# A change to a kernel

A Trainium2 kernel in raw Bass. Each change is traced through the code before it is run; then its result is given, and at the end why.

## The inputs

From the reference program:

~~~python
kernel_name = 'mk_seq_postln_d1_jaxref_r4_1978d0'
~~~

The reference program's inputs, by name, type and shape:

~~~text
L0_attn_x: float32 [4, 1024, 256]
L0_attn_Wq: float32 [256, 256]
L0_attn_Wk: float32 [256, 256]
L0_attn_Wv: float32 [256, 256]
L0_attn_Wfc: float32 [256, 256]
L0_ffn_router_weight: float32 [32, 256]
L0_ffn_router_bias: float32 [32]
L0_ffn_gate_w: float32 [32, 128, 256]
L0_ffn_up_w: float32 [32, 128, 256]
L0_ffn_down_w: float32 [32, 256, 128]
L0_ffn_shared_gate_w: float32 [256, 256]
L0_ffn_shared_up_w: float32 [256, 256]
L0_ffn_shared_down_w: float32 [256, 256]
~~~

## The kernel

This version passes the check below. Parts that the changes do not touch are left out, as marked.

~~~python
from contextlib import ExitStack
import concourse.bass as bass
from concourse import mybir
F32 = mybir.dt.float32
BF16 = mybir.dt.bfloat16
U32 = mybir.dt.uint32
I32 = mybir.dt.int32
ALU = mybir.AluOpType
ACT = mybir.ActivationFunctionType
AX = mybir.AxisListType.X
P = 128
NTOK, DM = 4096, 256
NT = NTOK // P
KC = DM // P
NH = 16
HD = DM // NH
NE, EI = 32, 128
TOPK, NGROUP = 4, 4
GSZ = NE // NGROUP
SHI = 256
SCALE = 2.5
EPS = 1e-5
CT = 512
CH = NTOK // CT
TPC = CT // P
SLOT = 8
GRP = CT // SLOT
QB, KB = 2, 4
HALF = 2
# ... lines 30 to 38 stand in the diff
assert NE == 1 << EBITS
SLOTS = 2 * P
PADS = SLOTS + SLOTS // QUAD
REGION = NTOK + P
XROWS = NE * REGION + QUAD * P
NOWHERE = 1 << 18
# ... lines 45 to 50 stand in the diff
    q_slots = nc.dram_tensor("q_slots", [CH, SLOT, DM, GRP], F32).ap()
    k_slots = nc.dram_tensor("k_slots", [CH, SLOT, DM, GRP], F32).ap()
    v_slots = nc.dram_tensor("v_slots", [CH, SLOT, DM, GRP], F32).ap()
    o_slots = nc.dram_tensor("o_slots", [CH, SLOT, DM, GRP], F32).ap()
    with ExitStack() as ctx:
# ... lines 56 to 61 left out
        def over(tensor, at, *shape):
            size = 1
            for n in shape:
                size *= n
            part = tensor[:, at:at + size]
            if len(shape) == 2:
                return part.rearrange("p (a b) -> p a b", a=shape[0])
            if len(shape) == 3:
                return part.rearrange("p (a b c) -> p a b c", a=shape[0], b=shape[1])
            return part
        wqkv_sb = sb("wqkv_sb", [P, KC, 3 * DM])
        wfc_sb = sb("wfc_sb", [P, KC, DM])
        wr_sb = sb("wr_sb", [P, KC, NE])
        bias_sb = sb("bias_sb", [P, NE])
        wsgu_sb = sb("wsgu_sb", [P, KC, 2 * SHI])
        wsd_sb = sb("wsd_sb", [P, SHI // P, DM])
        wgu_sb = sb("wgu_sb", [P, NE * KC * 2 * EI])
        wd_sb = sb("wd_sb", [P, NE * DM])
        prod = sb("prod", [P, 25 * DM])
        ident = sb("ident", [P, P])
# ... lines 82 to 91 left out
        t2_mask = sb("t2_mask", [P, 2])
# ... lines 93 to 95 left out
        PTx = over(wgu_sb, 10240, HALF, 4 * SUP, 2 * NH)
        soft = over(wgu_sb, 12288, HALF, 512)
        expd = over(wgu_sb, 13312, HALF, 512)
        PT = over(wgu_sb, 14336, HALF, 512)
        O_sb = over(wgu_sb, 15360, HD * GRP)
        xT_sb = [over(wd_sb, i * 1024, KC, CT) for i in range(2)]
        QT = over(wd_sb, 2048, KC, CT)
        KT = over(wd_sb, 3072, KC, CT)
        VT = over(wd_sb, 4096, KC, CT)
        OT = [over(wd_sb, 5120 + i * 1024, KC, CT) for i in range(2)]
# ... lines 106 to 113 stand in the diff
        psum_row = sb("psum_row", [P, HALF, 4 * SUP])
        prec = sb("prec", [P, HALF, 4 * SUP])
        stats = sb("stats", [P, TPC, 6])
        mvt = sb("mvt", [P, TPC, 2])
# ... lines 118 to 123 stand in the diff
        sig = sb("sig", [P, TPC, NE])
# ... lines 125 to 163 left out
        before = sb("before", [1, SLOTS // QUAD], U32)
# ... lines 165 to 173 left out
        ws = [over(prod, 8 * DM + 4 * ROW + 8 * P + i * 2 * KC * 2 * EI, 2, KC * 2 * EI) for i in range(2)]
        zt = [over(wgu_sb, i * TPC * TOPK * DM, TPC * TOPK, DM).rearrange("p (t k) c -> p t k c", k=TOPK)
# ... lines 176 to 182 stand in the diff
        y_ready res_ready st mvs veps_ready rstd_ready x1_ready
        x1T_ps x1T_copied logits_ready eneg_ready gu_ready th_ready gth_ready hs_ready sd_ready sx_ready
# ... lines 185 to 189 left out
        S = {name: sem(name) for name in SEMS}
# ... lines 191 to 197 left out
        NSMALL = 5 * 16
        NCONST = 13
# ... lines 200 to 214 left out
        def fill_padding(eng, first, last, filled):
            with eng.Fori(first, last) as e:
                row = eng.value_load(tab[0:1, bass.ds(e + PADS, 1)], min_val=0, max_val=XROWS - P)
# ... lines 218 to 223 stand in the diff
                if n >= 2:
                    sp.wait_ge(S["proj_ready"], 6 * (n - 1))
                sp.dma_start(xT_sb[n % 2][:, :, :], xT[n * P:(n + 1) * P, :].rearrange("p (k t) -> p k t", k=KC))\
                    .then_inc(xT_loaded[n % 2], 16)
            def load_x(n):
                if n >= 2:
                    sp.wait_ge(S["res_ready"], 2 * (n - 1))
                sp.dma_start(x_sb[n % 2][:, :, :],
                             x[n * CT:(n + 1) * CT, :].rearrange("(k p) c -> p k c", p=P))\
                    .then_inc(x_loaded[n % 2], 16)
            def write_slots(dram, tensor, n, done, landed):
                sp.wait_ge(S["evac"], 6 * n + done)
                for hh in range(KC):
                    sp.dma_start(slot_rows(dram, n)[hh * P:(hh + 1) * P],
                                 tensor[:, hh, :].rearrange("p (t g) -> p t g", t=SLOT))\
                        .then_inc(landed, 16)
            def write_v(n):
                sp.wait_ge(S["evac"], 6 * n + 6)
                for hh in range(KC):
                    for t in range(2):
                        sp.dma_start(v_slots[n].rearrange("(c t) r g -> t r c g", t=2)[t, hh * P:(hh + 1) * P],
                                     VT[:, hh, t * 256:(t + 1) * 256].rearrange("p (c g) -> p c g", c=4))\
                            .then_inc(S["v_wr"], 16)
            def read_q(n):
                sp.wait_ge(S["q_wr"], 32 * (n + 1))
                if n:
                    sp.wait_ge(S["s_ready"], 2 * n)
                rows = q_slots[n].rearrange("t (d h) g -> (t d) (h g)", d=HD)
                for half in range(QB):
                    sp.dma_start(Q2[half * 64:(half + 1) * 64, half * 1024:(half + 1) * 1024],
                                 rows[half * 64:(half + 1) * 64, :]).then_inc(S["q_rd"], 16)
            def read_k(n):
                sp.wait_ge(S["k_wr"], 32 * (n + 1))
                rows = k_slots[n].rearrange("t (d h) g -> (t d) (h g)", d=HD)
                for t in range(SLOT):
                    sp.dma_start(K2[t * HD:(t + 1) * HD, (t % KB) * 1024:(t % KB + 1) * 1024],
                                 rows[t * HD:(t + 1) * HD, :]).then_inc(S["k_rd"], 16)
            def read_v(n):
                sp.wait_ge(S["v_wr"], 64 * (n + 1))
                if n:
                    sp.wait_ge(S["o_ready"], 2 * n)
                rows = v_slots[n].rearrange("t (j d) g -> (t j) (d g)", d=HD)
                for c in range(KB):
                    sp.dma_start(V2[c * 32:(c + 1) * 32, c * 1024:(c + 1) * 1024],
                                 rows[c * 32:(c + 1) * 32, :]).then_inc(S["v_rd"], 16)
            def write_o(n):
                sp.wait_ge(S["o_copied"], 2 * (n + 1))
                sp.dma_start(o_slots[n].rearrange("t (h d) g -> (t h) (d g)", d=HD), O_sb).then_inc(S["o_wr"], 16)
            def read_o(n):
                sp.wait_ge(S["o_wr"], 16 * (n + 1))
                if n >= 2:
                    sp.wait_ge(S["y_ready"], 2 * (n - 1))
                for hh in range(KC):
                    sp.dma_start(OT[n % 2][:, hh, :].rearrange("p (t g) -> p t g", t=SLOT),
                                 slot_rows(o_slots, n)[hh * P:(hh + 1) * P]).then_inc(S["o_rd"], 16)
            load_xT(0)
            sp.dma_start(wqkv_sb[:, :, :], wqkv).then_inc(S["qkv_w"], 16)
            load_xT(1)
            for dst, src in ((wfc_sb[:, :, :], wfc), (wr_sb[:, :, :], wr), (wsgu_sb[:, :, :], wsgu),
# ... lines 283 to 318 stand in the diff
            fill_padding(sp, FILL_ACT, FILL_SP, S["filled_sp"])
            for i in range(TPC):
                sp.wait_ge(scattered[i], 16 * TOPK * CH)
            sp.wait_ge(S["filled_act"], 16 * FILL_ACT)
            sp.wait_ge(S["filled_sp"], 16 * (FILL_SP - FILL_ACT))
            sp.wait_ge(S["filled_pool"], 16 * (NE - FILL_SP))
# ... lines 325 to 349 left out
        def _(pool):
# ... lines 351 to 369 left out
            pool.affine_select(out=ident[:, :], in_=ident[:, :], compare_op=ALU.is_equal, fill=0.0,
                               base=0, pattern=[[-1, P]], channel_multiplier=1).then_inc(S["consts"], 1)
            pool.affine_select(out=before_b[:, :], in_=before_b[:, :], compare_op=ALU.is_gt, fill=0.0,
                               base=0, pattern=[[1, P]], channel_multiplier=-1).then_inc(S["consts"], 1)
            pool.iota(pad_rows[:, ID:ID + 1], [[0, 1]], base=NOWHERE, channel_multiplier=1,
                      allow_small_or_imprecise_dtypes=True).then_inc(S["consts"], 1)
            pool.memset(ranks_sb[:, TPC, :], 0.0).then_inc(S["consts"], 1)
            assert NCONST == 13
            pool.wait_ge(S["masks"], 4)
# ... lines 379 to 392 stand in the diff
                    pool.wait_ge(S["staged"], TPC * e + i + 1)
                    for k in range(TOPK):
                        pool.indirect_dma_start(
# ... lines 396 to 410 stand in the diff
                wait_apart(pool, S["ids_ready"], pair * 2 + par + 1)
                wait_apart(pool, S["cy_copied"], pair * 2 + par + 1)
# ... lines 413 to 435 left out
        def _(act):
            act.wait_ge(S["consts"], NCONST)
# ... lines 438 to 469 stand in the diff
                    act.wait_ge(S["o_ready"], 2 * p + hf + 1)
                    if p and hf == 0:
                        act.wait_ge(S["o_wr"], 16 * p)
                    to = O_sb.rearrange("p (d c f i) -> p f i c d", d=HD, c=4, f=HALF)
# ... lines 474 to 508 stand in the diff
            def copy_xT(n, par):
# ... lines 510 to 512 left out
                act.activation(xtT[par][:, :], banks[2][:, :], ACT.Copy).then_inc(S["cX_copied"], 1)
            def copy_y(n, par, old):
# ... lines 515 to 518 left out
                for j in range(2):
                    last = act.activation(y_sb[par][:, j, :], banks[6 + par][:, j * DM:(j + 1) * DM], ACT.Copy,
                                          scale=kept[par][:, j, 1:2])
# ... lines 522 to 535 left out
            for g in range(CH):
# ... lines 537 to 539 left out
                for t in range(TPC):
                    last = act.activation(o2[g % 2][:, t, :],
# ... lines 542 to 547 left out
            for i in range(2):
                act.wait_ge(stored[i], 16 * (CH // 2))
        @block.tensor
        def _(pe):
            pe.wait_ge(S["qkv_w"], 16)
            def mm(dst, lhsT, rhs, k, n):
# ... lines 554 to 562 stand in the diff
                                  OT[b % 2][:, k, i * P:(i + 1) * P], wfc_sb[:, k, :], k, KC)
                    if i % 2:
                        last.then_inc(S["y_ready"], 1)
            q_cols = Q2.rearrange("p (m g) -> p m g", g=GRP)
            k_cols = K2.rearrange("p (m g) -> p m g", g=GRP)
            v_cols = V2.rearrange("p (m g) -> p m g", g=GRP)
# ... lines 569 to 578 stand in the diff
                            g = c * 2 * SUP + hf * SUP + i
# ... lines 580 to 602 stand in the diff
                    for k in range(TOPK):
                        pe.matmul(ranks[:, i, :], before_b[:, :], onehot[:, i, k, :], start=False, stop=False)
                for i in range(TPC):
                    n = TPC - i
                    for k in range(TOPK):
                        last = pe.matmul(ranks[:, i + 1:, :], ones_b[:, :],
                                         onehot[:, i, k, :].unsqueeze(1).broadcast_to([P, n, NE]),
                                         start=False, stop=(i == TPC - 1 and k == TOPK - 1))
# ... lines 611 to 618 stand in the diff
                    for k in range(KC):
                        last = mm(banks[j % 2][:, :], wqkv_sb[:, k, j * P:(j + 1) * P], xT_sb[a % 2][:, k, :], k, KC)
# ... lines 621 to 633 stand in the diff
                                q = 2 * half + tb
                                at = 4 * i + 2 * tb + half
                                last = mm(banks[4 + hf][32 * q:32 * (q + 1), i * 64:(i + 1) * 64],
                                          PTx[:, hf, at, :],
                                          v_cols[:, :, q * 2 * SUP + hf * SUP + i], 0, 1)
# ... lines 639 to 694 stand in the diff
                if not (isinstance(n, int) and n < 1):
                    pe.wait_ge(S["cX_copied"], n)
                for j in range(2):
                    for k in range(KC):
                        c = (j * KC + k) * P
                        last = pe.transpose(banks[2][:, c:c + P], xt[par][:, j, k * P:(k + 1) * P], ident[:, :])
                last.then_inc(S["cX_ps"], 1)
            word = [None]
            def pairs(quad, par, has_prev, has_next):
# ... lines 704 to 712 left out
                for j in range(2):
                    for u in range(2):
                        for k in range(KC):
                            c = (j * KC + k) * P
                            w = (2 * k + u) * EI
                            last = mm(banks[par][:, (2 * u + j) * P:(2 * u + j + 1) * P],
# ... lines 719 to 745 left out
        def _(dve):
# ... lines 747 to 750 left out
            dve.tensor_scalar(lower[:, :], lower[:, :], 0.0, None, ALU.is_gt).then_inc(S["masks"], 1)
# ... lines 752 to 754 left out
            dve.tensor_copy(t2_mask[:, 1:2], bit_u[:, :]).then_inc(S["masks"], 1)
            dve.wait_ge(S["masks"], 3)
            dve.tensor_scalar(t2_mask[:, 0:1], t2_mask[:, 1:2], -1.0, 1.0, ALU.mult, ALU.add).then_inc(S["masks"], 1)
# ... lines 758 to 761 left out
            def residual(b):
                dve.wait_ge(x_loaded[b % 2], 16 * (b // 2 + 1))
                for pair in range(2):
                    dve.wait_ge(S["y_ready"], 2 * b + pair + 1)
                    dve.tensor_tensor(res[:, 2 * pair:2 * pair + 2, :], x_sb[b % 2][:, 2 * pair:2 * pair + 2, :],
                                      banks[pair][:, :].rearrange("p (i c) -> p i c", c=DM), ALU.add)\
                        .then_inc(S["res_ready"], 1)
                for i in range(TPC):
                    if i % 2 == 0:
                        dve.wait_ge(S["res_ready"], 2 * b + i // 2 + 1)
                    dve.bn_stats(stats[:, i, :], res[:, i, :]).then_inc(S["st"], 1)
                for i in range(TPC):
                    dve.wait_ge(S["st"], TPC * b + i + 1)
                    dve.bn_aggr(mvt[:, i, :], stats[:, i, :]).then_inc(S["mvs"], 1)
                dve.wait_ge(S["mvs"], TPC * (b + 1))
# ... lines 777 to 786 stand in the diff
            def spread(tensor, hf):
                return tensor[:, hf, :].unsqueeze(2).broadcast_to([P, 4 * SUP, NH])
            def parts(tensor, hf):
                return tensor[:, hf, :].rearrange("p (i j) -> p i j", j=NH)
            def shift(p, hf):
                dve.wait_ge(S["s_ready"], 2 * p + hf + 1)
                dve.tensor_reduce(smax[:, hf, :], score_view(hf), AX, ALU.max).then_inc(S["smax"], 1)
                dve.wait_ge(S["smax"], 2 * p + hf + 1)
                dve.tensor_tensor(parts(soft, hf), score_view(hf), spread(smax, hf), ALU.subtract)\
                    .then_inc(S["qk_shift"], 1)
            def weights(p, hf):
                dve.wait_ge(S["exp_ready"], 2 * p + hf + 1)
                dve.tensor_reduce(psum_row[:, hf, :], parts(expd, hf), AX, ALU.add).then_inc(S["p_sum"], 1)
# ... lines 800 to 804 left out
                dve.wait_ge(S["p_norm"], 2 * p + hf + 1)
# ... lines 806 to 823 stand in the diff
                                  ranks_sb[:, 0:TPC, :].unsqueeze(2).broadcast_to([P, TPC, TOPK, NE]), ALU.mult)\
                    .then_inc(S["rk"], 1)
                dve.wait_ge(S["rk"], RK * e + 2)
                dve.tensor_reduce(rank[:, :, :], wsel[:, :, :, :], AX, ALU.add).then_inc(S["rk"], 1)
                dve.wait_ge(S["rk"], RK * e + 3)
                for i in range(TPC):
                    if e:
                        dve.wait_ge(scattered[i], 16 * TOPK * e)
                dve.scalar_tensor_tensor(out=pos[:, :, :], in0=bidx[:, :, 0:TOPK], scalar=float(REGION),
                                         in1=rank[:, :, :], op0=ALU.mult, op1=ALU.add).then_inc(S["pos_ready"], 1)
            def gated(b, f):
                dve.wait_ge(S["th_ready"], 2 * b + f + 1)
                dve.scalar_tensor_tensor(out=th[:, f, :], in0=th[:, f, :], scalar=1.0, in1=banks[GB[f]][:, :],
                                         op0=ALU.add, op1=ALU.mult).then_inc(S["gth_ready"], 1)
                dve.wait_ge(S["gth_ready"], 2 * b + f + 1)
                if b and f == 0:
# ... lines 840 to 852 stand in the diff
                at(dve.reciprocal(sig[:, :, :].rearrange("p t e -> p (t e)"), eneg1[:, :]))
                after()
# ... lines 855 to 872 left out
                at(dve.tensor_tensor(beats[:, :, :, :].rearrange("p t g h -> p (t g h)"),
                                     beats[:, :, :, :].rearrange("p t g h -> p (t g h)"),
# ... lines 875 to 893 stand in the diff
                                  bidx[:, :, 0:TOPK].unsqueeze(3).broadcast_to([P, TPC, TOPK, NE]),
# ... lines 895 to 907 left out
                if b:
                    dve.wait_ge(S["staged"], TPC * b)
                dve.scalar_tensor_tensor(out=idw[:, :, :, 1], in0=w4[:, :, :], scalar=SCALE / 2,
                                         in1=wrec[:, :].unsqueeze(2).broadcast_to([P, TPC, TOPK]),
# ... lines 912 to 932 stand in the diff
                return ins.then_inc(S["b"], 1)
            def after():
                dve.wait_ge(S["b"], steps[0])
            dve.wait_ge(S["rk"], RK * (CH - 1) + 1)
# ... lines 937 to 956 left out
            after()
            at(dve.scalar_tensor_tensor(out=slot_row[:, 0:2], in0=slot_e[:, :], scalar=float(REGION),
# ... lines 959 to 964 stand in the diff
            at(dve.tensor_copy(pack[0][:, :], experts[:, :, QUAD - 1]))
            at(dve.tensor_tensor(tab[0:1, PADS:PADS + NE], region0[0:1, :], ranks_sb[0:1, TPC, :], ALU.add))
# ... lines 967 to 980 left out
            after()
# ... lines 982 to 987 stand in the diff
                if not (isinstance(n, int) and n < 2):
                    dve.wait_ge(S["kept"], n - 1)
                dve.tensor_copy(meta[par][:, :, :], xt[par][:, :, ID:ID + 2]).then_inc(S["cmeta"], 1)
            def copy_weights(n, par, quad, slot):
# ... lines 992 to 994 left out
                for j in range(2):
                    last = dve.tensor_copy(ws[par][:, j, :],
# ... lines 997 to 1059 left out
            for g in range(CH + 2):
                if chunk(g):
                    add_picks(g)
                if chunk(g - 2):
# ... lines 1064 to 1070 stand in the diff
           L0_ffn_router_bias, L0_ffn_gate_w, L0_ffn_up_w, L0_ffn_down_w, L0_ffn_shared_gate_w,
# ... lines 1072 to 1085 left out
    ins = {
# ... lines 1087 to 1107 left out
~~~

## The check

Each version is built for the chip and then run in the instruction-level simulator with its race detector on. The run must end, and the outputs must be finite and agree with the reference within bounds. A version can fail by a data race, a semaphore race, a deadlock, NaN or inf, wrong values, a read of memory that it has not written, or a refusal by the build. The simulator fills memory that was never written with NaN and refuses most reads of bytes that still belong to an earlier tile. The race detector takes semaphore waits and drains, with what follows from them, as order. Queue order serves between TensorE's matmuls and transposes, except in the row-tile case below; on another engine it does not order a compute instruction's write after an earlier compute instruction's read, whatever the distance. It also counts as data races, when nothing orders them, two engines on one PSUM bank and 32-partition quadrant, reads included; two matmuls from different row tiles of one tiling mode into one bank and quadrant; and two Pool instructions in which different Q7 cores both read or both write the same 16 partitions, the cores being counted from each operand's start partition. A wait on an engine's compute instruction covers its earlier compute instructions. Most reads of SBUF or PSUM bytes last written under another tensor's name are refused, padding included.

## Change 1, to the kernel above

~~~diff
--- before.py
+++ after.py
@@ -30,9 +30,12 @@
 SUP = GRP // 4 // HALF
 ZWAYS = 4
 GB = (2, 0)
+RING = 4
+GATES_AT = {0: 2, 1: 4, 2: 6, 3: 7}
+DOWN_AT = {0: 3, 1: 5, 2: 7, 3: 8}
 ROW = DM + 8
 ID, WT = DM, DM + 1
-FILL_ACT, FILL_SP = 10, 20
+FILL_ACT, FILL_SP = 8, 23
 QUAD = 4
 MAXTILES = NTOK * TOPK // P + NE - 1
 EBITS = 5
@@ -45,6 +48,10 @@
 assert MAXTILES + QUAD <= SLOTS
 def chunk(n):
     return 0 <= n < CH
+def gates_before(step):
+    return sum(at < step for at in GATES_AT.values())
+def downs_until(step):
+    return sum(at <= step for at in DOWN_AT.values())
 def build(nc, xT, x, wqkv, wfc, wr, rbias, wsgu, wsd, wgu, wd, out):
     xs = nc.dram_tensor("expert_rows", [XROWS, ROW], F32).ap()
     z = nc.dram_tensor("pick_rows", [TOPK * NTOK, DM], F32).ap()
@@ -106,8 +113,7 @@
         WD_EARLY, GU_EARLY = 5120 // DM, 6144 // (KC * 2 * EI)
         x_sb = [over(prod, i * 1024, TPC, DM) for i in range(2)]
         res = over(prod, 2048, TPC, DM)
-        x1 = [over(prod, 3072 + i * 1024, TPC, DM) for i in range(2)]
-        x1T_sb = over(prod, 5120, KC, CT)
+        x1T = [over(wd_sb, 7168, KC, CT)] + [over(prod, 3328 + i * 1024, KC, CT) for i in range(RING - 1)]
         th = sb("th", [P, 2, CT])
         hsT = sb("hsT", [P, 2, CT])
         smax = sb("smax", [P, HALF, 4 * SUP])
@@ -118,6 +124,7 @@
         vepst = sb("vepst", [P, TPC])
         rstdt = sb("rstdt", [P, TPC])
         sx = sb("sx", [P, NT * DM])
+        x1 = [over(sx, b * TPC * DM, TPC, DM) for b in range(CH)]
         stage = sb("stage", [P, TPC, TOPK, ROW])
         eneg = sb("eneg", [P, TPC * NE])
         eneg1 = sb("eneg1", [P, TPC * NE])
@@ -176,7 +183,7 @@
               for i in range(ZWAYS)]
         o2 = [over(wd_sb, i * TPC * DM, TPC, DM) for i in range(2)]
         banks = [bank(f"bank{i}") for i in range(8)]
-        tr_ps = banks[3]
+        tr_ps = banks[7]
         SEMS = """xT_loaded0 xT_loaded1 x_loaded0 x_loaded1 qkv_w small_w big_w consts pads cast zeros bits masks
         q_wr k_wr v_wr o_wr q_rd k_rd v_rd o_rd
         proj_ready evac s_ready smax qk_shift exp_ready p_sum p_rec p_norm pT ptx_ready o_ready o_copied
@@ -218,6 +225,8 @@
                 eng.dma_start(xs[bass.ds(row, P), :], pad_rows[:, :]).then_inc(filled, 16)
         def slot_rows(dram, n):
             return dram[n].rearrange("t r g -> r t g")
+        def turn_bank(b):
+            return 2 if b < CH - 1 else 4
         @block.sync
         def _(sp):
             def load_xT(n):
@@ -283,36 +292,48 @@
                              (wsd_sb[:, :, :], wsd), (bias_sb[:, :], rbias)):
                 sp.dma_start(dst, src).then_inc(S["small_w"], 16)
             sp.wait_ge(S["zeros"], 3)
-            for s in range(CH + 2):
-                a, p, q = s, s - 1, s - 2
-                if s == CH:
+            write_slots(q_slots, QT, 0, 2, S["q_wr"])
+            write_slots(k_slots, KT, 0, 4, S["k_wr"])
+            read_q(0)
+            read_k(0)
+            write_v(0)
+            load_xT(2)
+            write_slots(q_slots, QT, 1, 2, S["q_wr"])
+            write_slots(k_slots, KT, 1, 4, S["k_wr"])
+            write_v(1)
+            load_xT(3)
+            for s in range(CH + 1):
+                a = s + 2
+                if chunk(s):
+                    read_v(s)
+                if chunk(s - 1):
+                    write_o(s - 1)
+                    read_o(s - 1)
+                if chunk(s):
+                    load_x(s)
+                if chunk(s + 1):
+                    read_q(s + 1)
+                    read_k(s + 1)
+                if chunk(a):
+                    write_slots(q_slots, QT, a, 2, S["q_wr"])
+                    write_slots(k_slots, KT, a, 4, S["k_wr"])
+                    write_v(a)
+                    if chunk(a + 2):
+                        load_xT(a + 2)
+                if s == CH - 2:
                     sp.wait_ge(S["v_wr"], 64 * CH)
                     sp.wait_ge(S["proj_ready"], 6 * CH)
                     sp.dma_start(wd_sb[:, 0:WD_EARLY * DM], wd[:, 0:WD_EARLY * DM]).then_inc(S["big_w"], 16)
-                    sp.wait_ge(S["s_ready"], 2 * CH)
-                    width = GU_EARLY * KC * 2 * EI
-                    sp.dma_start(wgu_sb[:, 0:width], wgu[:, 0:width]).then_inc(S["big_w"], 16)
-                if chunk(q):
-                    write_o(q)
-                if chunk(p):
-                    read_v(p)
-                if chunk(q):
-                    read_o(q)
-                    load_x(q)
-                if chunk(a):
-                    write_slots(q_slots, QT, a, 2, S["q_wr"])
-                    write_slots(k_slots, KT, a, 4, S["k_wr"])
-                    read_q(a)
-                    read_k(a)
-                    write_v(a)
-                    if chunk(a + 2):
-                        load_xT(a + 2)
+            sp.wait_ge(S["s_ready"], 2 * CH)
+            width = GU_EARLY * KC * 2 * EI
+            sp.dma_start(wgu_sb[:, 0:width], wgu[:, 0:width]).then_inc(S["big_w"], 16)
             sp.wait_ge(S["o_ready"], 2 * CH)
             sp.wait_ge(S["o_rd"], 32 * CH)
             half = (GU_EARLY + 10) * KC * 2 * EI
             sp.dma_start(wgu_sb[:, width:half], wgu[:, width:half]).then_inc(S["big_w"], 16)
             sp.dma_start(wgu_sb[:, half:], wgu[:, half:]).then_inc(S["big_w"], 16)
             sp.wait_ge(S["y_ready"], 2 * CH)
+            sp.wait_ge(S["gu_ready"], 2 * (RING + 1))
             sp.dma_start(wd_sb[:, WD_EARLY * DM:NE * DM], wd[:, WD_EARLY * DM:NE * DM])\
                 .then_inc(S["big_w"], 16)
             quads = n_quads(sp)
@@ -379,14 +400,6 @@
             def invert(b):
                 pool.wait_ge(S["veps_ready"], b + 1)
                 pool.tensor_tensor(rstdt[:, :], vepst[:, :], neg_half[:, :], ALU.pow).then_inc(S["rstd_ready"], 1)
-            def expand(p, hf):
-                pool.wait_ge(S["pT"], 2 * p + hf + 1)
-                if p:
-                    pool.wait_ge(S["o_ready"], 2 * p - 1 + hf)
-                for t2 in range(QB):
-                    pool.tensor_scalar(PTx[:, hf, :, t2 * NH:(t2 + 1) * NH],
-                                       PT[:, hf, :].rearrange("p (i m) -> p i m", m=NH),
-                                       t2_mask[:, t2:t2 + 1], None, ALU.mult).then_inc(S["ptx_ready"], 1)
             def scatter_rows(e):
                 pool.wait_ge(S["pos_ready"], e + 1)
                 for i in range(TPC):
@@ -396,15 +409,11 @@
                             xs, bass.IndirectOffsetOnAxis(ap=pos[:, i, k:k + 1], axis=0),
                             stage[:, i, k, :], None, bounds_check=XROWS - 1,
                             oob_is_err=False).then_inc(scattered[i], 16)
-            for s in range(CH + 4):
-                p, b, e = s - 1, s - 3, s - 4
-                if chunk(p):
-                    for hf in range(HALF):
-                        expand(p, hf)
-                if chunk(b):
-                    invert(b)
-                if chunk(e):
-                    scatter_rows(e)
+            for s in range(CH + 2):
+                if chunk(s - 1):
+                    invert(s - 1)
+                if chunk(s - 2):
+                    scatter_rows(s - 2)
             quads = n_quads(pool)
             fill_padding(pool, FILL_SP, NE, S["filled_pool"])
             def scatter_y(pair, par):
@@ -438,32 +447,39 @@
             for i in range(QUAD):
                 act.dma_start(xs[NE * REGION + i * P:NE * REGION + (i + 1) * P, :], pad_rows[:, :])\
                     .then_inc(S["pads"], 16)
-            def exponents(p):
-                for hf in range(HALF):
-                    act.wait_ge(S["qk_shift"], 2 * p + hf + 1)
-                    act.activation(expd[:, hf, :], soft[:, hf, :], ACT.Exp, scale=HD ** -0.5)\
-                        .then_inc(S["exp_ready"], 1)
-            def stage_rows(e):
+            def exponents(p, hf):
+                act.wait_ge(S["qk_shift"], 2 * p + hf + 1)
+                act.activation(expd[:, hf, :], soft[:, hf, :], ACT.Exp, scale=HD ** -0.5)\
+                    .then_inc(S["exp_ready"], 1)
+            def expand(p, hf):
+                act.wait_ge(S["pT"], 2 * p + hf + 1)
+                if p:
+                    act.wait_ge(S["o_ready"], 2 * p - 1 + hf)
+                for t2 in range(QB):
+                    act.activation(PTx[:, hf, :, t2 * NH:(t2 + 1) * NH],
+                                   PT[:, hf, :].rearrange("p (i m) -> p i m", m=NH),
+                                   ACT.Copy, scale=t2_mask[:, t2:t2 + 1]).then_inc(S["ptx_ready"], 1)
+            def stage_rows(e, tiles):
                 act.wait_ge(S["x1_ready"], TPC * (e + 1))
                 act.wait_ge(S["idw_ready"], 2 * e + 2)
-                for i in range(TPC):
+                for i in tiles:
                     if e:
                         act.wait_ge(scattered[i], 16 * TOPK * e)
                     act.activation(stage[:, i, :, 0:DM],
-                                   x1[e % 2][:, i, :].unsqueeze(1).broadcast_to([P, TOPK, DM]), ACT.Copy)
+                                   x1[e][:, i, :].unsqueeze(1).broadcast_to([P, TOPK, DM]), ACT.Copy)
                     act.activation(stage[:, i, :, ID:ID + 2], idw[:, i, :, :], ACT.Copy).then_inc(S["staged"], 1)
-            def evacuate(a):
-                for j, (dst, landed) in enumerate(((QT, "q_wr"), (QT, "q_wr"), (KT, "k_wr"), (KT, "k_wr"))):
-                    act.wait_ge(S["proj_ready"], 6 * a + j + 1)
+            def evacuate(a, j):
+                act.wait_ge(S["proj_ready"], 6 * a + j + 1)
+                if j < 4:
+                    dst, landed = ((QT, "q_wr"), (KT, "k_wr"))[j // 2]
                     if a and j % 2 == 0:
                         act.wait_ge(S[landed], 32 * a)
                     act.activation(dst[:, j % 2, :], banks[j % 2][:, :], ACT.Copy).then_inc(S["evac"], 1)
-                for j in range(2):
-                    act.wait_ge(S["proj_ready"], 6 * a + j + 5)
-                    if a and j == 0:
+                else:
+                    if a and j == 4:
                         act.wait_ge(S["v_wr"], 64 * a)
-                    act.activation(VT[:, j, :].rearrange("p (s q g) -> p s q g", s=SLOT, q=4),
-                                   banks[j][:, :].rearrange("p (q s g) -> p s q g", s=SLOT, q=4),
+                    act.activation(VT[:, j - 4, :].rearrange("p (s q g) -> p s q g", s=SLOT, q=4),
+                                   banks[j - 4][:, :].rearrange("p (q s g) -> p s q g", s=SLOT, q=4),
                                    ACT.Copy).then_inc(S["evac"], 1)
             def copy_o(p):
                 for hf in range(HALF):
@@ -474,35 +490,61 @@
                     act.activation(to[:, hf, :, :, :],
                                    banks[4 + hf][:, :].rearrange("p (i c d) -> p i c d", c=4, d=HD), ACT.Copy)\
                         .then_inc(S["o_copied"], 1)
-            def shared_inputs(b):
+            def router_inputs(b):
                 for k in range(KC):
                     act.wait_ge(S["x1T_ps"], KC * b + k + 1)
-                    if b:
-                        act.wait_ge(S["gu_ready"], 2 * b)
-                    act.activation(x1T_sb[:, k, :], banks[2 + k][:, :], ACT.Copy).then_inc(S["x1T_copied"], 1)
+                    if b >= RING:
+                        act.wait_ge(S["gu_ready"], 2 * (b - RING + 1))
+                    act.activation(x1T[b % RING][:, k, :], banks[turn_bank(b) + k][:, :], ACT.Copy)\
+                        .then_inc(S["x1T_copied"], 1)
                 act.wait_ge(S["logits_ready"], b + 1)
                 if b:
                     act.wait_ge(S["onehot_ready"], b)
-                act.activation(eneg[:, :], banks[6][:, 0:TPC * NE], ACT.Exp, scale=-1.0).then_inc(S["eneg_ready"], 1)
-                for f in range(2):
-                    act.wait_ge(S["gu_ready"], 2 * b + f + 1)
-                    if b:
-                        act.wait_ge(S["hs_ready"], 2 * b - 1 + f)
-                    act.activation(th[:, f, :], banks[GB[f]][:, :], ACT.Tanh, scale=0.5).then_inc(S["th_ready"], 1)
-            for s in range(CH + 4):
-                a, p, q, b, e = s, s - 1, s - 2, s - 3, s - 4
-                if s == 1:
-                    evacuate(a)
-                if chunk(p):
-                    exponents(p)
-                if chunk(q):
-                    copy_o(q)
-                if chunk(e):
-                    stage_rows(e)
-                if chunk(a) and s != 1:
-                    evacuate(a)
-                if chunk(b):
-                    shared_inputs(b)
+                act.activation(eneg[:, :], banks[6][:, 256:256 + TPC * NE], ACT.Exp, scale=-1.0)\
+                    .then_inc(S["eneg_ready"], 1)
+            def half_tanh(n, f):
+                act.wait_ge(S["gu_ready"], 2 * n + f + 1)
+                if n:
+                    act.wait_ge(S["hs_ready"], 2 * n - 1 + f)
+                act.activation(th[:, f, :], banks[GB[f]][:, :], ACT.Tanh, scale=0.5).then_inc(S["th_ready"], 1)
+            act.wait_ge(S["masks"], 4)
+            for a in range(2):
+                for j in range(6):
+                    evacuate(a, j)
+            for s in range(CH):
+                if chunk(s + 2):
+                    evacuate(s + 2, 0)
+                exponents(s, 0)
+                if chunk(s + 2):
+                    evacuate(s + 2, 1)
+                exponents(s, 1)
+                if chunk(s + 2):
+                    for j in range(2, 5):
+                        evacuate(s + 2, j)
+                expand(s, 0)
+                if chunk(s + 2):
+                    evacuate(s + 2, 5)
+                expand(s, 1)
+                if chunk(s - 2):
+                    stage_rows(s - 2, range(TPC))
+                copy_o(s)
+                if chunk(s - 1):
+                    router_inputs(s - 1)
+                for n, at in GATES_AT.items():
+                    if at == s:
+                        half_tanh(n, 0)
+                        half_tanh(n, 1)
+            stage_rows(CH - 2, range(2))
+            half_tanh(4, 0)
+            router_inputs(CH - 1)
+            half_tanh(4, 1)
+            stage_rows(CH - 2, range(2, TPC))
+            half_tanh(5, 0)
+            stage_rows(CH - 1, range(TPC))
+            half_tanh(5, 1)
+            for n in range(6, CH):
+                half_tanh(n, 0)
+                half_tanh(n, 1)
             act.wait_ge(S["tab_ready"], 1)
             fill_padding(act, 0, FILL_ACT, S["filled_act"])
             quads = n_quads(act)
@@ -554,9 +596,11 @@
                 return pe.matmul(dst, lhsT, rhs, start=(k == 0), stop=(k == n - 1))
             def out_project(b):
                 pe.wait_ge(S["o_rd"], 32 * (b + 1))
-                pe.wait_ge(S["evac"], 6 * min(b + 3, CH))
+                pe.wait_ge(S["evac"], 6 * min(b + 4, CH))
                 if b:
-                    pe.wait_ge(S["hs_ready"], 2 * b)
+                    pe.wait_ge(S["res_ready"], 2 * b)
+                if gates_before(b + 1):
+                    pe.wait_ge(S["hs_ready"], 2 * gates_before(b + 1))
                 for i in range(TPC):
                     for k in range(KC):
                         last = mm(banks[i // 2][:, (i % 2) * DM:(i % 2 + 1) * DM],
@@ -569,10 +613,12 @@
             def score(p):
                 pe.wait_ge(S["q_rd"], 32 * (p + 1))
                 pe.wait_ge(S["k_rd"], 128 * (p + 1))
-                if p >= 1:
+                if p:
                     pe.wait_ge(S["qk_shift"], 2 * p)
-                if p >= 3:
-                    pe.wait_ge(S["hs_ready"], 2 * (p - 2) - 1)
+                if p >= 2:
+                    pe.wait_ge(S["x1T_copied"], KC * (p - 1))
+                if gates_before(p):
+                    pe.wait_ge(S["hs_ready"], 2 * gates_before(p) - 1)
                 for hf in range(HALF):
                     for i in range(SUP):
                         for c in range(4):
@@ -580,23 +626,25 @@
                             last = mm(banks[2 + hf][32 * c:32 * (c + 1), i * 64:(i + 1) * 64],
                                       q_cols[:, :, g], k_cols[:, :, g], 0, 1)
                     last.then_inc(S["s_ready"], 1)
-            def shared_down(e):
-                pe.wait_ge(S["hs_ready"], 2 * (e + 1))
-                if e:
-                    pe.wait_ge(S["sx_ready"], 2 * e)
-                pe.wait_ge(S["eneg_ready"], e + 1)
+            def shared_down(n):
+                pe.wait_ge(S["hs_ready"], 2 * (n + 1))
+                if n:
+                    pe.wait_ge(S["sx_ready"], 2 * n)
+                if n in DOWN_AT:
+                    pe.wait_ge(S["o_copied"], 2 * DOWN_AT[n])
+                else:
+                    pe.wait_ge(S["x1T_copied"], KC * CH)
                 for i in range(TPC):
                     for k in range(2):
-                        last = mm(banks[7 - i // 2][:, (i % 2) * DM:(i % 2 + 1) * DM],
+                        last = mm(banks[4 + i // 2][:, (i % 2) * DM:(i % 2 + 1) * DM],
                                   hsT[:, k, i * P:(i + 1) * P], wsd_sb[:, k, :], k, 2)
                     if i % 2:
                         last.then_inc(S["sd_ready"], 1)
             def count_picks(e):
                 pe.wait_ge(S["onehot_ready"], e + 1)
-                pe.wait_ge(S["o_copied"], 2 * min(e + 2, CH - 1) + 1)
                 if e:
                     pe.wait_ge(S["rk"], RK * e - (RK - 1))
-                ranks = banks[4][:, 0:(TPC + 1) * NE].rearrange("p (i e) -> p i e", e=NE)
+                ranks = banks[6][:, 0:(TPC + 1) * NE].rearrange("p (i e) -> p i e", e=NE)
                 pe.matmul(ranks, ident[:, :],
                           ranks_sb[:, TPC, :].unsqueeze(1).broadcast_to([P, TPC + 1, NE]), start=True, stop=False)
                 for i in range(TPC):
@@ -611,8 +659,10 @@
                 last.then_inc(S["rank_ready"], 1)
             def project(a):
                 pe.wait_ge(xT_loaded[a % 2], 16 * (a // 2 + 1))
-                if a >= 3:
-                    pe.wait_ge(S["res_ready"], 2 * (a - 2))
+                if a >= 4:
+                    pe.wait_ge(S["res_ready"], 2 * (a - 3))
+                if gates_before(a - 2):
+                    pe.wait_ge(S["hs_ready"], 2 * gates_before(a - 2))
                 for j in range(6):
                     if 6 * a + j >= 2:
                         pe.wait_ge(S["evac"], 6 * a + j - 1)
@@ -621,13 +671,12 @@
                     last.then_inc(S["proj_ready"], 1)
             def weigh(p):
                 pe.wait_ge(S["v_rd"], 64 * (p + 1))
-                e = p - 3
+                if downs_until(p):
+                    pe.wait_ge(S["sx_ready"], 2 * downs_until(p))
                 for hf in range(HALF):
                     pe.wait_ge(S["ptx_ready"], 4 * p + 2 * (hf + 1))
                     if p:
                         pe.wait_ge(S["o_copied"], 2 * p - 1 + hf)
-                    if chunk(e) and hf == 0:
-                        pe.wait_ge(S["rk"], RK * e + 1)
                     for i in range(SUP):
                         for tb in range(2):
                             for half in range(2):
@@ -639,56 +688,84 @@
                     last.then_inc(S["o_ready"], 1)
             def turn(b):
                 pe.wait_ge(S["x1_ready"], TPC * (b + 1))
-                pe.wait_ge(S["qk_shift"], 2 * min(b + 3, CH))
-                if b:
-                    pe.wait_ge(S["hs_ready"], 2 * b)
+                if b < CH - 1:
+                    pe.wait_ge(S["qk_shift"], 2 * (b + 2))
+                else:
+                    pe.wait_ge(S["o_copied"], 2 * CH)
+                    pe.wait_ge(S["sx_ready"], 2 * downs_until(CH))
                 for k in range(KC):
                     for i in range(TPC):
-                        last = pe.transpose(banks[2 + k][:, i * P:(i + 1) * P], x1[b % 2][:, i, k * P:(k + 1) * P],
-                                            ident[:, :])
+                        last = pe.transpose(banks[turn_bank(b) + k][:, i * P:(i + 1) * P],
+                                            x1[b][:, i, k * P:(k + 1) * P], ident[:, :])
                     last.then_inc(S["x1T_ps"], 1)
-            def gates(b):
+            def logits(b):
                 pe.wait_ge(S["x1T_copied"], KC * (b + 1))
                 if b:
-                    pe.wait_ge(S["sx_ready"], 2 * b)
+                    pe.wait_ge(S["eneg_ready"], b)
                 for i in range(TPC):
                     for k in range(KC):
-                        last = mm(banks[6][:, i * NE:(i + 1) * NE], x1T_sb[:, k, i * P:(i + 1) * P], wr_sb[:, k, :],
-                                  k, KC)
+                        last = mm(banks[6][:, 256 + i * NE:256 + (i + 1) * NE],
+                                  x1T[b % RING][:, k, i * P:(i + 1) * P], wr_sb[:, k, :], k, KC)
                 last.then_inc(S["logits_ready"], 1)
-                pe.wait_ge(S["evac"], 6 * min(b + 4, CH))
-                for f in range(2):
-                    for u in range(2):
-                        at = u * SHI + f * P
-                        for k in range(KC):
-                            last = mm(banks[GB[f] + u][:, :], wsgu_sb[:, k, at:at + P], x1T_sb[:, k, :], k, KC)
-                    last.then_inc(S["gu_ready"], 1)
-            for s in range(CH + 4):
-                a, p, q, b, e = s, s - 1, s - 2, s - 3, s - 4
-                if s == 1:
-                    pe.wait_ge(S["consts"], NCONST)
-                    pe.wait_ge(S["small_w"], NSMALL)
-                if s == 1:
-                    project(a)
-                if chunk(p):
-                    score(p)
-                if chunk(q):
-                    weigh(q)
-                if chunk(b):
-                    out_project(b)
-                if chunk(e):
-                    shared_down(e)
-                    count_picks(e)
-                if chunk(a) and s != 1:
-                    project(a)
-                if chunk(b):
-                    turn(b)
-                    gates(b)
+            def half_gates(n, f):
+                if f == 0:
+                    pe.wait_ge(S["x1T_copied"], KC * GATES_AT.get(n, CH - 1))
+                else:
+                    pe.wait_ge(S["res_ready"], 2 * GATES_AT.get(n, CH))
+                if n:
+                    pe.wait_ge(S["hs_ready"], 2 * n - 1 + f)
+                if n == CH - 1:
+                    pe.wait_ge(S["x1T_copied"], KC * CH)
+                for u in range(2):
+                    at = u * SHI + f * P
+                    for k in range(KC):
+                        last = mm(banks[GB[f] + u][:, :], wsgu_sb[:, k, at:at + P], x1T[n % RING][:, k, :], k, KC)
+                last.then_inc(S["gu_ready"], 1)
+            project(0)
+            project(1)
+            pe.wait_ge(S["consts"], NCONST)
+            pe.wait_ge(S["small_w"], NSMALL)
+            for s in range(CH):
+                score(s)
+                for n, at in DOWN_AT.items():
+                    if at == s:
+                        shared_down(n)
+                if chunk(s + 2):
+                    project(s + 2)
+                if chunk(s - 1):
+                    out_project(s - 1)
+                if chunk(s - 2):
+                    count_picks(s - 2)
+                weigh(s)
+                if chunk(s - 1):
+                    turn(s - 1)
+                    logits(s - 1)
+                for n, at in GATES_AT.items():
+                    if at == s:
+                        half_gates(n, 0)
+                        half_gates(n, 1)
+            out_project(CH - 1)
+            shared_down(3)
+            count_picks(CH - 2)
+            half_gates(4, 0)
+            turn(CH - 1)
+            logits(CH - 1)
+            half_gates(4, 1)
+            shared_down(4)
+            half_gates(5, 0)
+            count_picks(CH - 1)
+            half_gates(5, 1)
             pe.wait_ge(S["b"], BSTEPS)
             for c in range(4):
                 last = pe.transpose(tr_ps[0:1, c * P:(c + 1) * P], slot_row[:, c:c + 1], ident[:, :])
             last.then_inc(S["tabT"], 1)
+            shared_down(5)
+            for n in range(6, CH):
+                half_gates(n, 0)
+                half_gates(n, 1)
+                shared_down(n)
             pe.wait_ge(S["big_w"], 16 * NBIG)
+            pe.wait_ge(S["hs_ready"], 2 * CH)
             quads = n_quads(pe)
             def transposes(n, par, quad):
                 pe.wait_ge(xt_loaded[par], quad * 32 + 32)
@@ -777,10 +854,8 @@
                 dve.tensor_scalar(vepst[:, :], mvt[:, :, 1], EPS, None, ALU.add).then_inc(S["veps_ready"], 1)
             def normalise(b):
                 dve.wait_ge(S["rstd_ready"], b + 1)
-                if b >= 2:
-                    dve.wait_ge(S["staged"], TPC * (b - 1))
                 for i in range(TPC):
-                    dve.tensor_scalar(x1[b % 2][:, i, :], res[:, i, :], mvt[:, i, 0:1], rstdt[:, i:i + 1],
+                    dve.tensor_scalar(x1[b][:, i, :], res[:, i, :], mvt[:, i, 0:1], rstdt[:, i:i + 1],
                                       ALU.subtract, ALU.mult).then_inc(S["x1_ready"], 1)
             def score_view(hf):
                 return banks[2 + hf][:, :].rearrange("p (i j) -> p i j", j=NH)
@@ -806,18 +881,17 @@
                 if p:
                     dve.wait_ge(S["ptx_ready"], 4 * p - 2 + 2 * hf)
                 dve.transpose(PT[:, hf, :], soft[:, hf, :]).then_inc(S["pT"], 1)
-            def add_shared(e):
+            def add_shared(n):
+                dve.wait_ge(S["staged"], TPC * (n + 1))
                 for pair in range(2):
-                    dve.wait_ge(S["sd_ready"], 2 * e + pair + 1)
-                    at = (TPC * e + 2 * pair) * DM
-                    dve.tensor_tensor(sx[:, at:at + 2 * DM].rearrange("p (i c) -> p i c", c=DM),
-                                      x1[e % 2][:, 2 * pair:2 * pair + 2, :],
-                                      banks[7 - pair][:, :].rearrange("p (i c) -> p i c", c=DM), ALU.add)\
+                    dve.wait_ge(S["sd_ready"], 2 * n + pair + 1)
+                    dve.tensor_tensor(x1[n][:, 2 * pair:2 * pair + 2, :], x1[n][:, 2 * pair:2 * pair + 2, :],
+                                      banks[4 + pair][:, :].rearrange("p (i c) -> p i c", c=DM), ALU.add)\
                         .then_inc(S["sx_ready"], 1)
             def place(e):
                 dve.wait_ge(S["rank_ready"], e + 1)
                 dve.tensor_copy(ranks_sb[:, :, :],
-                                banks[4][:, 0:(TPC + 1) * NE].rearrange("p (i e) -> p i e", e=NE))\
+                                banks[6][:, 0:(TPC + 1) * NE].rearrange("p (i e) -> p i e", e=NE))\
                     .then_inc(S["rk"], 1)
                 dve.wait_ge(S["rk"], RK * e + 1)
                 dve.tensor_tensor(wsel[:, :, :, :], onehot[:, :, :, :],
@@ -840,13 +914,13 @@
                     dve.wait_ge(S["sd_ready"], 2 * b)
                 dve.scalar_tensor_tensor(out=hsT[:, f, :], in0=th[:, f, :], scalar=0.5, in1=banks[GB[f] + 1][:, :],
                                          op0=ALU.mult, op1=ALU.mult).then_inc(S["hs_ready"], 1)
-            def route(b):
-                done = [0]
-                def at(ins):
-                    done[0] += 1
-                    return ins.then_inc(S["route"], 1)
-                def after():
-                    dve.wait_ge(S["route"], b * ROUTE + done[0])
+            done = [0]
+            def at(ins):
+                done[0] += 1
+                return ins.then_inc(S["route"], 1)
+            def after():
+                dve.wait_ge(S["route"], done[0])
+            def rank_groups(b):
                 dve.wait_ge(S["eneg_ready"], b + 1)
                 at(dve.tensor_scalar(eneg1[:, :], eneg[:, :], 1.0, None, ALU.add))
                 after()
@@ -875,19 +949,18 @@
                                      ties[:, :, :, :].rearrange("p t g h -> p (t g h)"), ALU.add))
                 after()
                 at(dve.tensor_reduce(grank[:, :], beats[:, :, :, :].rearrange("p t g h -> p (t g) h"), AX, ALU.add))
-                gated(b, 0)
                 after()
                 at(dve.scalar_tensor_tensor(out=masked[:, :].rearrange("p (g e) -> p g e", e=GSZ),
                                             in0=grank[:, :].unsqueeze(2).broadcast_to([P, TPC * NGROUP, GSZ]),
                                             scalar=2.0, in1=sfc[:, :].rearrange("p (g e) -> p g e", e=GSZ),
                                             op0=ALU.is_lt, op1=ALU.mult))
+            def pick(b):
                 after()
                 for i in range(TPC):
                     at(dve.max(best[:, i, :], masked[:, i * NE:(i + 1) * NE]))
                 after()
                 for i in range(TPC):
                     at(dve.max_index(bidx[:, i, :], best[:, i, :], masked[:, i * NE:(i + 1) * NE]))
-                gated(b, 1)
                 after()
                 dve.tensor_tensor(onehot[:, :, :, :],
                                   iota_e[:, :].unsqueeze(1).unsqueeze(1).broadcast_to([P, TPC, TOPK, NE]),
@@ -912,21 +985,39 @@
                                          op0=ALU.mult, op1=ALU.mult).then_inc(S["idw_ready"], 1)
                 dve.tensor_scalar(idw[:, :, :, 0], outid[:, :, :], float(b * CT * TOPK), None, ALU.add)\
                     .then_inc(S["idw_ready"], 1)
-                assert done[0] == ROUTE
-            for s in range(CH + 4):
-                p, b, e = s - 1, s - 3, s - 4
-                if chunk(p):
-                    for hf in range(HALF):
-                        shift(p, hf)
-                        weights(p, hf)
-                if chunk(b):
-                    residual(b)
-                if chunk(e):
-                    add_shared(e)
-                    place(e)
-                if chunk(b):
-                    normalise(b)
-                    route(b)
+            for s in range(CH):
+                shift(s, 0)
+                shift(s, 1)
+                weights(s, 0)
+                weights(s, 1)
+                if chunk(s - 2):
+                    pick(s - 2)
+                if chunk(s - 1):
+                    residual(s - 1)
+                    normalise(s - 1)
+                if chunk(s - 2):
+                    place(s - 2)
+                for n, when in DOWN_AT.items():
+                    if when == s:
+                        add_shared(n)
+                if chunk(s - 1):
+                    rank_groups(s - 1)
+                for n, when in GATES_AT.items():
+                    if when == s:
+                        gated(n, 0)
+                        gated(n, 1)
+            pick(CH - 2)
+            residual(CH - 1)
+            normalise(CH - 1)
+            add_shared(3)
+            place(CH - 2)
+            gated(4, 0)
+            rank_groups(CH - 1)
+            gated(4, 1)
+            pick(CH - 1)
+            add_shared(4)
+            gated(5, 0)
+            place(CH - 1)
             steps = [0]
             def at(ins):
                 steps[0] += 1
@@ -959,6 +1050,7 @@
                                         in1=slot_k[:, :], op0=ALU.mult, op1=ALU.add))
             at(dve.tensor_scalar(slot_row[:, 2:4], slot_e[:, :], float(NE - 1), None, ALU.min))
             assert steps[0] == BSTEPS
+            gated(5, 1)
             dve.wait_ge(S["tabT"], 1)
             at(dve.tensor_copy(tab[0:1, 0:SLOTS], tr_ps[0:1, 0:SLOTS]))
             experts = tr_ps[0:1, SLOTS:2 * SLOTS].rearrange("p (q j) -> p q j", j=QUAD)
@@ -982,6 +1074,11 @@
             at(dve.tensor_tensor(tab_u[:, SLOTS + 1:PADS], before[:, 1:], packed[:, 1:], ALU.bitwise_or))
             after()
             dve.memset(quadf[:, :], 0.0).then_inc(S["tab_ready"], 1)
+            add_shared(5)
+            for n in range(6, CH):
+                gated(n, 0)
+                gated(n, 1)
+                add_shared(n)
             quads = n_quads(dve)
             def copy_meta(n, par, quad):
                 dve.wait_ge(xt_loaded[par], quad * 32 + 32)
@@ -1064,7 +1161,6 @@
                     scale_mean(g - 2)
                 if chunk(g - 1):
                     moments(g - 1)
-ROUTE = 39
 RK = 3
 BSTEPS = 13
 def kernel(L0_attn_x, L0_attn_Wq, L0_attn_Wk, L0_attn_Wv, L0_attn_Wfc, L0_ffn_router_weight,
~~~

### Trace

1. Hunks in order.
 - Constants: RING, GATES_AT, DOWN_AT; the fill split moves to 8/23.
 - Helpers gates_before and downs_until.
 - x1T becomes a ring of four: one in wd_sb at 7168, three in prod from 3328. x1 becomes views of sx.
 - tr_ps moves from bank 3 to bank 7. turn_bank gives 2, or 4 for the last chunk.
 - SP: reordered loads and stores, and a new wait on gu_ready.
 - Pool: expand removed, loop shortened. ACT: expand added, evacuate and exponents split, router_inputs and half_tanh split.
 - PE: waits rewritten in out_project, score, shared_down (now banks 4,5), count_picks (bank 4 to bank 6, columns 0..159), project, weigh (its rk wait removed), turn, logits (bank 6, columns 256..383) and half_gates.
 - DVE: add_shared in place in x1; place reads bank 6; route split into rank_groups and pick; new order.
 - ROUTE removed.

2. Space of the views. x1T[0] covers wd_sb 7168..8191, and NE*DM = 8192, so it fits above OT (5120..7167). x1T[1..3] cover prod 3328..6399, and 25*256 = 6400. sx holds 32*256 columns, and x1[7] ends at 8192. All three fit.

3. Does the late wd load overwrite x1T[0] in use? It writes from 5120 on. Users of ring slot 0 are chunks 0 and 4. SP waits `S["gu_ready"], 2 * (RING + 1)` = 10, which is half_gates(4,1), and logits(4) comes earlier on PE. The wait closes it. The early wd load (0..5119) follows v_wr 512 and proj_ready 48; SP has also passed read_q(7) and read_k(7), which wait for q_wr and k_wr 256.

4. Ring reuse. router_inputs(4) at ACT step 5 waits gu_ready 2, from half_gates(0) at PE step 2; b=5 waits 4 (step 4), b=6 waits 6 (step 6), b=7 waits 8 (step 7). Each gate precedes its wait in PE order, so there is neither overwrite nor cycle here.

5. x1 in place: who still reads x1[n] when add_shared(n) writes it? ACT staging is covered by `dve.wait_ge(S["staged"], TPC * (n + 1))`. PE's transposes in turn(n) precede shared_down(n), whose sd_ready is waited on. For n=0, DVE adds at step 3, while staging of 0 is in ACT step 2. Closed.

6. expand on ACT: `scale=t2_mask[:, t2:t2 + 1]` is a [P,1] scale, legal for an ACTIVATE, and `act.wait_ge(S["masks"], 4)` orders the mask's write. PTx reuse waits o_ready 2p-1+hf. Closed.

7. Deadlock, first trips. PE runs project(0), project(1), score(0), project(2), weigh(0). ACT evacuates chunks 0 and 1, then evacuate(2,0), exponents(0,0), and so on, which matches the evac waits. Step 1: out_project(0) wants evac 24 and o_rd 32. project(3) precedes it on PE, ACT's evacuate(3,5) precedes expand(1,1), and write_o(0)/read_o(0) need only copy_o(0). Step 3: shared_down(0) wants hs_ready 2 and o_copied 6, both from step 2. Tail: turn(7) wants sx_ready 8, from add_shared(3), whose sd_ready comes earlier on PE. half_gates(4,0) wants hs_ready 7, from step 7. scatter_rows(6) wants the second half of staging 6, which follows half_tanh(4,1) on ACT; nothing before that needs the scatter. No cycle appears.

8. Banks 4 and 5: weigh, shared_down and the last turn. weigh(3) waits sx_ready 2, shared_down(0) waits o_copied 6, turn(7) waits o_copied 16 and sx_ready 8, and shared_down(4) waits x1T_copied 16. Each evacuation is waited for.

9. Banks 2 and 3: score(2) waits x1T_copied 2, covering ACT's reads of turn(0); turn(1) waits qk_shift 6, covering DVE's reads of score(2). half_gates(0,0) waits x1T_copied 4. score(3) waits hs_ready 1. Ordered.

10. Bank 6 now has two tenants: ranks at columns 0..159 and logits at 256..383, all 128 partitions. The columns are disjoint, but the Trainium skill's PSUM page says a different address in the same bank and quadrant still collides, and that guarding must be by bank × quadrant. has_written survives: the whole accumulation of count_picks is contiguous on PE, so no logits matmul falls inside it.

11. Bank 6, count_picks against ACT's eneg read. count_picks(0) at step 2 waits onehot_ready 1, which follows eneg_ready 1. logits(1) comes later on PE. Ordered.

12. Bank 6, logits(b) against DVE's `dve.tensor_copy(ranks_sb..., banks[6]...)` in place(b-1). Is the read finished before the write? Step s=2:
 - PE: count_picks(0) (rank_ready 1), weigh(2), turn(1), logits(1).
 - DVE: pick(0), residual(1), normalise(1) (x1_ready 8), then place(0) with rk 1.
 - turn(1) waits x1_ready 8 and qk_shift 6. Both are raised on DVE before place(0).
 - logits(1) waits `S["x1T_copied"], KC * (b + 1)` = 4 and `S["eneg_ready"], b` = 1.

13. Could an indirect wait cover place(0)? x1T_copied 4 comes from ACT's copies after turn(1). Before them ACT ran exponents(2), expand(2), stage_rows(0) and copy_o(2); their waits go to qk_shift 6, pT 6, idw_ready 2 and x1_ready 4, all raised before place(0), and chunk 0 has no scattered wait. weigh(2) has downs_until(2) = 0, so no sx wait. out_project(1) waits res_ready 2 and has gates_before(2) = 0. count_picks(0) has e = 0, so its rk wait is skipped. The first rk wait on PE is count_picks(1), at step 3. The removed lines `if chunk(e) and hf == 0: pe.wait_ge(S["rk"], RK * e + 1)` once held that order for the old ranks bank, and no equal stands in logits. So PE's write of bank 6 and DVE's read of bank 6 are unordered.

14. Other trips. At s=3, weigh(3) waits sx_ready 2, and add_shared(0) follows place(1) on DVE, so logits(2) is ordered by chance; the same holds at 5 and 7. At s=4, weigh(4) waits only sx_ready 2, from step 3, so logits(3) against place(2) is open again; likewise at s=6. In the tail, add_shared(3) precedes place(6), so turn(7)'s sx_ready 8 does not cover it. ACT's eneg read at s=2 waits logits_ready 2 and onehot_ready 1, also before place(0), so that read against DVE's copy is open as well.

15. tr_ps in bank 7: among the printed lines, the later stages write it only after further PE program steps. Lines 704 to 745 are partly left out, so nothing is concluded from them.

16. Weighing. The space, ring, deadlock and other bank checks close. Bank 6 does not: logits(1) at step 2 has no wait that follows place(0)'s read, and the detector counts order through waits, not through timing. The numbers themselves would probably come out right, since the columns are disjoint and the copy tends to run early, which leaves the detector as the likely first reporter. The forecast is a data race on PSUM bank 6 between PE (or ACT) and DVE.

Verdict before the run: it fails with a data race (chance of passing: 6 in 100).

### Result

The version failed with a data race.

~~~text
PsumBankConflict: PSUM bank conflict (core 0): PE WRITE(bank6) and the earlier DVE READ(bank6) both use PSUM bank 6, partitions 0-31, and nothing orders them: the earlier instruction is DVE instruction #116 and engine PE is only synchronized with DVE instructions through #115.
Prior Instruction I-4518 : DVE TensorCopy wait:S[rank_ready]>=1 out=[dt.float32@ranks_sb_set:[[160, 128], [1, 160]]] in=[dt.float32@bank6_set:[[512, 128], [1, 160]]]  update:S[rk]++1
Current Instruction I-2454 :  PE Matmult wait:S[eneg_ready]>=1 out=[dt.float32@bank6_set+256:[[512, 128], [1, 32]]] in=[dt.float32@wr_sb_set:[[64, 128], [1, 32]], dt.float32@prod_set+3328:[[6400, 128], [1, 128]]] start_tensor_calc=True stop_tensor_calc=False tile_size=(128, 128) tile_position=(0, 0) 
~~~

## Trying a fix

Steps 12 to 14 found this. The operand `prod_set+3328` is `x1T[1]` and the wait is for `eneg_ready` 1, so the PE write is `logits(1)`. The copy that raises `rk` is in `place(0)`. PE covers DVE #115, not #116. `logits(b)` must wait for `rk` at RK * b - (RK - 1).

~~~diff
--- before.py
+++ after.py
@@ -703,4 +703,5 @@
                 if b:
                     pe.wait_ge(S["eneg_ready"], b)
+                    pe.wait_ge(S["rk"], RK * b - (RK - 1))
                 for i in range(TPC):
                     for k in range(KC):
~~~

The first `rk` increment of place(b-1) makes the count RK * b - 2, so logits(b) now follows the bank 6 read, and ACT's eneg read follows through `logits_ready`. The copy needs only count_picks(b-1), earlier on PE, and DVE work that precedes logits(b); in the tail add_shared(3) needs shared_down(3), also earlier. No cycle is visible. The main risk is a hidden fault in the left-out expert stage, or another bank handover. Chance of passing: 82 in 100.

The patched version passed the check.

The pass confirms the cure: `logits(b)` now follows the copy of `place(b-1)`, and ACT's read follows through `logits_ready`. The patched version was not run on a chip. Both tenants stay in bank 6, but the overlap of the logits matmuls with that copy is given up. The same wait in `turn(b)` would also do, holding PE back earlier.

## Why change 1 failed

Deciding rule, from the check and the PSUM page: two engines are kept apart by bank and quadrant, so disjoint columns do not help. In the kernel before the change the two results lay in different banks, and the `rk` wait in `weigh` guarded the ranks bank. The logits bank needed no `rk` wait: there the DVE read was that of `add_shared`, and `gates` waited for it with `sx_ready` at 2 * b. The change moved that result to banks 4 and 5 and dropped this wait too, while the read in `place` came into bank 6.

A chip has the same hazard: the page measures TensorE writes against VectorE reads as a collision with wrong read data, if they overlap in time. Not run on a chip.

The trace in hindsight. The forecast was right, and by the real cause. Steps 12 and 13 decided it.

Recounted, step 14's further openings hold: `logits(3)`, `logits(5)` and `logits(7)` against `place(2)`, `place(4)` and `place(6)`, while sx_ready 2, 4 and 6 order the trips at steps 3, 5 and 7. The message shows only the first pair; the patched version orders all of these with one wait, which the trips at steps 3, 5 and 7 did not need.

Step 15 rested on left-out lines and concluded nothing. Step 16's remark that values would probably come out right was a guess, not run.

To carry over. When a change moves a PSUM result into a bank that another engine still reads, check for each trip that waits, direct or through other engines, order the new write and that read, by bank and quadrant and not by column; note which wait was removed along with the old bank.
